# Pool memset ordering in the key and query stacks, and the scratch buffer for the second attention-block RMS pass

A Trainium2 kernel in raw Bass, reviewed for correctness before it was run.

## The reference

~~~python
import numpy as np
import jax
import jax.numpy as jnp
def _softmax(x, axis=-1):
    return jax.nn.softmax(x, axis=axis)
def _gelu(x):
    return jax.nn.gelu(x, approximate=True)
def _silu(x):
    return jax.nn.silu(x)
def _sigmoid(x):
    return jax.nn.sigmoid(x)
def _layernorm(x, axis=-1, eps=1e-05):
    m = jnp.mean(x, axis=axis, keepdims=True)
    v = jnp.var(x, axis=axis, keepdims=True)
    return (x - m) / jnp.sqrt(v + eps)
def _scatter_add(tgt, idx, src, axis=0):
    return tgt.at[idx].add(src)
def _segment_sum(src, seg, n):
    return jax.ops.segment_sum(src, seg, n)
kernel_name = 'mk_cond_seq_d4_seqx_r4_2cd273'
def setup_inputs(seed: int=0):
    np.random.seed(seed)
    _w = jnp.asarray
    def _rec_inputs():
        import jax
        import jax.numpy as jnp
        _rk = jax.random.key(seed)
        x = -0.000125 + 0.9999 * jax.random.normal(jax.random.fold_in(_rk, 1), (4, 512, 256), jnp.float32)
        _lenS = 512 - jax.random.randint(jax.random.fold_in(_rk, 7), (4,), 0, max(1, 512 // 4) + 1, jnp.int32)
        _lenS2 = 512 - jax.random.randint(jax.random.fold_in(_rk, 8), (4,), 0, max(1, 512 // 4) + 1, jnp.int32)
        cond_256 = 0.000887014 + 1.03683 * jax.random.normal(jax.random.fold_in(_rk, 11), (4, 64), jnp.float32)
        return (x, cond_256)
    x, cond_256 = _rec_inputs()
    def _L0_cond_setup():
        import jax, jax.numpy as jnp
        import numpy as np
        EPS = 1e-05
        key = jax.random.key(seed)
        k1, k2, k3, k4 = jax.random.split(key, 4)
        b, t, d, num_con = (8, 1024, 256, 64)
        return {'input': jax.random.normal(k1, (b, t, d), dtype=jnp.float32), 'convInfo': jax.random.normal(k2, (b, num_con), dtype=jnp.float32), 'weight': jnp.ones((d,), dtype=jnp.float32), 'bias': jnp.zeros((d,), dtype=jnp.float32), 'lin_w': jax.random.normal(k3, (d, num_con), dtype=jnp.float32) * (1.0 / np.sqrt(num_con)), 'lin_b': jax.random.normal(k4, (d,), dtype=jnp.float32) * 0.01}
    _L0_cond_all = _L0_cond_setup()
    _L0_cond_in = {k: v for k, v in _L0_cond_all.items() if k in ('weight', 'bias', 'lin_w', 'lin_b')}
    del _L0_cond_all
    def _L1_cond_setup():
        import jax, jax.numpy as jnp
        import numpy as np
        DIM = 256
        BN = 128
        H = 64
        DELTA_SCALE = 0.1
        key = jax.random.key(seed)
        ks = jax.random.split(key, 10)
        B, L = (16, 512)
        def init(k, shape, fan_in):
            bound = 1.0 / np.sqrt(fan_in)
            return jax.random.uniform(k, shape, jnp.float32, -bound, bound)
        return {'x': jax.random.normal(ks[0], (B, L, DIM), jnp.float32), 'h_lang': jax.random.normal(ks[1], (B, H), jnp.float32), 'Wd': init(ks[2], (BN, DIM), DIM), 'bd': init(ks[3], (BN,), DIM), 'Wu': init(ks[4], (DIM, BN), BN), 'bu': init(ks[5], (DIM,), BN), 'Wdd': init(ks[6], (BN * DIM, H), H), 'bdd': init(ks[7], (BN * DIM,), H), 'Wdu': init(ks[8], (DIM * BN, H), H), 'bdu': init(ks[9], (DIM * BN,), H)}
    _L1_cond_all = _L1_cond_setup()
    _L1_cond_in = {k: v for k, v in _L1_cond_all.items() if k in ('Wd', 'bd', 'Wu', 'bu', 'Wdd', 'bdd', 'Wdu', 'bdu')}
    del _L1_cond_all
    def _L2_cond_setup():
        import jax, jax.numpy as jnp
        import numpy as np
        EPS = 1e-06
        def act_quant(x):
            scale = 127.0 / jnp.clip(jnp.max(jnp.abs(x), axis=-1, keepdims=True), 1e-05, None)
            return jnp.clip(jnp.round(x * scale), -128.0, 127.0) / scale
        def weight_quant(w):
            scale = 1.0 / jnp.clip(jnp.mean(jnp.abs(w)), 1e-05, None)
            return jnp.clip(jnp.round(w * scale), -1.0, 1.0) / scale
        key = jax.random.key(seed)
        k0, k1, k2, k3, k4 = jax.random.split(key, 5)
        B, S, D, FF, C = (4, 1024, 256, 1024, 64)
        return {'x': jax.random.normal(k0, (B, S, D), jnp.float32), 'cond': jax.random.normal(k1, (B, C), jnp.float32), 'norm_w': jax.random.normal(k2, (D, C), jnp.float32) * 0.02, 'up_w': jax.random.normal(k3, (2 * FF, D), jnp.float32) * 0.02, 'down_w': jax.random.normal(k4, (D, FF), jnp.float32) * 0.02}
    _L2_cond_all = _L2_cond_setup()
    _L2_cond_in = {k: v for k, v in _L2_cond_all.items() if k in ('norm_w', 'up_w', 'down_w')}
    del _L2_cond_all
    def _L3_cond_setup():
        import jax, jax.numpy as jnp
        import numpy as np
        from math import sqrt
        D_MODEL = 256
        N_HEADS = 16
        D_T = 64
        D_HID = 4 * D_MODEL
        EPS = 1e-06
        def _rmsnorm(x):
            return x * jax.lax.rsqrt(jnp.mean(x * x, axis=-1, keepdims=True) + EPS)
        def _ada_rmsnorm(x, t, gamma_w, beta_w):
            gamma = (t @ gamma_w.T)[:, None, :]
            beta = (t @ beta_w.T)[:, None, :]
            return gamma * _rmsnorm(x) + beta
        def _attention(x, W_q, W_k, W_v, W_o):
            b, l, dm = x.shape
            d_head = dm // N_HEADS
            scale = sqrt(N_HEADS / dm)
            def split(y):
                return y.reshape(b, l, N_HEADS, d_head).transpose(0, 2, 1, 3)
            q = split(x @ W_q.T)
            k = split(x @ W_k.T)
            v = split(x @ W_v.T)
            attn = jax.nn.softmax(scale * jnp.einsum('bnqd,bnkd->bnqk', q, k), axis=-1)
            o = jnp.einsum('bnqk,bnkd->bnqd', attn, v)
            o = o.transpose(0, 2, 1, 3).reshape(b, l, dm)
            return o @ W_o.T
        def _swiglu(x, gate_w, hidden_w, out_w, out_b):
            return jax.nn.silu(x @ gate_w.T) * (x @ hidden_w.T) @ out_w.T + out_b
        key = jax.random.key(seed)
        ks = jax.random.split(key, 16)
        s = 0.02
        inp = {'x': jax.random.normal(ks[0], (4, 512, D_MODEL), dtype=jnp.float32), 't': jax.random.normal(ks[1], (4, D_T), dtype=jnp.float32), 'attn_gamma_w': jax.random.normal(ks[2], (D_MODEL, D_T), dtype=jnp.float32) * s, 'attn_beta_w': jax.random.normal(ks[3], (D_MODEL, D_T), dtype=jnp.float32) * s, 'W_q': jax.random.normal(ks[4], (D_MODEL, D_MODEL), dtype=jnp.float32) * s, 'W_k': jax.random.normal(ks[5], (D_MODEL, D_MODEL), dtype=jnp.float32) * s, 'W_v': jax.random.normal(ks[6], (D_MODEL, D_MODEL), dtype=jnp.float32) * s, 'W_o': jax.random.normal(ks[7], (D_MODEL, D_MODEL), dtype=jnp.float32) * s, 'attn_alpha_w': jax.random.normal(ks[8], (D_MODEL, D_T), dtype=jnp.float32) * s, 'ffn_gamma_w': jax.random.normal(ks[9], (D_MODEL, D_T), dtype=jnp.float32) * s, 'ffn_beta_w': jax.random.normal(ks[10], (D_MODEL, D_T), dtype=jnp.float32) * s, 'gate_w': jax.random.normal(ks[11], (D_HID, D_MODEL), dtype=jnp.float32) * s, 'hidden_w': jax.random.normal(ks[12], (D_HID, D_MODEL), dtype=jnp.float32) * s, 'out_w': jax.random.normal(ks[13], (D_MODEL, D_HID), dtype=jnp.float32) * s, 'out_b': jnp.zeros((D_MODEL,), dtype=jnp.float32), 'ffn_alpha_w': jax.random.normal(ks[14], (D_MODEL, D_T), dtype=jnp.float32) * s}
        return inp
    _L3_cond_all = _L3_cond_setup()
    _L3_cond_in = {k: v for k, v in _L3_cond_all.items() if k in ('attn_gamma_w', 'attn_beta_w', 'W_q', 'W_k', 'W_v', 'W_o', 'attn_alpha_w', 'ffn_gamma_w', 'ffn_beta_w', 'gate_w', 'hidden_w', 'out_w', 'out_b', 'ffn_alpha_w')}
    del _L3_cond_all
    return {'x': x, 'cond_256': cond_256, 'L0_cond_weight': _L0_cond_in['weight'], 'L0_cond_bias': _L0_cond_in['bias'], 'L0_cond_lin_w': _L0_cond_in['lin_w'], 'L0_cond_lin_b': _L0_cond_in['lin_b'], 'L1_cond_Wd': _L1_cond_in['Wd'], 'L1_cond_bd': _L1_cond_in['bd'], 'L1_cond_Wu': _L1_cond_in['Wu'], 'L1_cond_bu': _L1_cond_in['bu'], 'L1_cond_Wdd': _L1_cond_in['Wdd'], 'L1_cond_bdd': _L1_cond_in['bdd'], 'L1_cond_Wdu': _L1_cond_in['Wdu'], 'L1_cond_bdu': _L1_cond_in['bdu'], 'L2_cond_norm_w': _L2_cond_in['norm_w'], 'L2_cond_up_w': _L2_cond_in['up_w'], 'L2_cond_down_w': _L2_cond_in['down_w'], 'L3_cond_attn_gamma_w': _L3_cond_in['attn_gamma_w'], 'L3_cond_attn_beta_w': _L3_cond_in['attn_beta_w'], 'L3_cond_W_q': _L3_cond_in['W_q'], 'L3_cond_W_k': _L3_cond_in['W_k'], 'L3_cond_W_v': _L3_cond_in['W_v'], 'L3_cond_W_o': _L3_cond_in['W_o'], 'L3_cond_attn_alpha_w': _L3_cond_in['attn_alpha_w'], 'L3_cond_ffn_gamma_w': _L3_cond_in['ffn_gamma_w'], 'L3_cond_ffn_beta_w': _L3_cond_in['ffn_beta_w'], 'L3_cond_gate_w': _L3_cond_in['gate_w'], 'L3_cond_hidden_w': _L3_cond_in['hidden_w'], 'L3_cond_out_w': _L3_cond_in['out_w'], 'L3_cond_out_b': _L3_cond_in['out_b'], 'L3_cond_ffn_alpha_w': _L3_cond_in['ffn_alpha_w']}
def reference(x, cond_256, L0_cond_weight, L0_cond_bias, L0_cond_lin_w, L0_cond_lin_b, L1_cond_Wd, L1_cond_bd, L1_cond_Wu, L1_cond_bu, L1_cond_Wdd, L1_cond_bdd, L1_cond_Wdu, L1_cond_bdu, L2_cond_norm_w, L2_cond_up_w, L2_cond_down_w, L3_cond_attn_gamma_w, L3_cond_attn_beta_w, L3_cond_W_q, L3_cond_W_k, L3_cond_W_v, L3_cond_W_o, L3_cond_attn_alpha_w, L3_cond_ffn_gamma_w, L3_cond_ffn_beta_w, L3_cond_gate_w, L3_cond_hidden_w, L3_cond_out_w, L3_cond_out_b, L3_cond_ffn_alpha_w):
    import jax
    import jax.numpy as jnp
    def _L0_cond_ref(input, convInfo, weight, bias, lin_w, lin_b):
        import jax, jax.numpy as jnp
        import numpy as np
        EPS = 1e-05
        mean = jnp.mean(input, axis=-1, keepdims=True)
        var = jnp.mean(jnp.square(input - mean), axis=-1, keepdims=True)
        out = (input - mean) * jax.lax.rsqrt(var + EPS) * weight + bias
        tar_bias = jnp.tanh(convInfo @ lin_w.T + lin_b)[:, None, :]
        out = out + tar_bias
        return out * weight + bias
    def _L1_cond_ref(x, h_lang, Wd, bd, Wu, bu, Wdd, bdd, Wdu, bdu):
        import jax, jax.numpy as jnp
        import numpy as np
        DIM = 256
        BN = 128
        H = 64
        DELTA_SCALE = 0.1
        B, L, D = x.shape
        dWd = ((h_lang @ Wdd.T + bdd) * DELTA_SCALE).reshape(B, BN, D)
        dWu = ((h_lang @ Wdu.T + bdu) * DELTA_SCALE).reshape(B, D, BN)
        Wd_b = Wd + dWd
        Wu_b = Wu + dWu
        down = jax.nn.relu(jnp.einsum('bld,bnd->bln', x, Wd_b) + bd)
        up = jnp.einsum('bln,bdn->bld', down, Wu_b) + bu
        return x + up
    def _L2_cond_ref(x, cond, norm_w, up_w, down_w):
        import jax, jax.numpy as jnp
        import numpy as np
        EPS = 1e-06
        def act_quant(x):
            scale = 127.0 / jnp.clip(jnp.max(jnp.abs(x), axis=-1, keepdims=True), 1e-05, None)
            return jnp.clip(jnp.round(x * scale), -128.0, 127.0) / scale
        def weight_quant(w):
            scale = 1.0 / jnp.clip(jnp.mean(jnp.abs(w)), 1e-05, None)
            return jnp.clip(jnp.round(w * scale), -1.0, 1.0) / scale
        scale = cond @ norm_w.T + 1.0
        ms = jnp.mean(x * x, axis=-1, keepdims=True)
        h = x * (scale[:, None, :] * jax.lax.rsqrt(ms + EPS))
        u = h @ up_w.T
        val, gate = jnp.split(u, 2, axis=-1)
        h = val * jax.nn.gelu(gate, approximate=False)
        hq = h + jax.lax.stop_gradient(act_quant(h) - h)
        wq = down_w + jax.lax.stop_gradient(weight_quant(down_w) - down_w)
        y = hq @ wq.T
        return y + x
    def _L3_cond_ref(x, t, attn_gamma_w, attn_beta_w, W_q, W_k, W_v, W_o, attn_alpha_w, ffn_gamma_w, ffn_beta_w, gate_w, hidden_w, out_w, out_b, ffn_alpha_w):
        import jax, jax.numpy as jnp
        import numpy as np
        from math import sqrt
        D_MODEL = 256
        N_HEADS = 16
        D_T = 64
        D_HID = 4 * D_MODEL
        EPS = 1e-06
        def _rmsnorm(x):
            return x * jax.lax.rsqrt(jnp.mean(x * x, axis=-1, keepdims=True) + EPS)
        def _ada_rmsnorm(x, t, gamma_w, beta_w):
            gamma = (t @ gamma_w.T)[:, None, :]
            beta = (t @ beta_w.T)[:, None, :]
            return gamma * _rmsnorm(x) + beta
        def _attention(x, W_q, W_k, W_v, W_o):
            b, l, dm = x.shape
            d_head = dm // N_HEADS
            scale = sqrt(N_HEADS / dm)
            def split(y):
                return y.reshape(b, l, N_HEADS, d_head).transpose(0, 2, 1, 3)
            q = split(x @ W_q.T)
            k = split(x @ W_k.T)
            v = split(x @ W_v.T)
            attn = jax.nn.softmax(scale * jnp.einsum('bnqd,bnkd->bnqk', q, k), axis=-1)
            o = jnp.einsum('bnqk,bnkd->bnqd', attn, v)
            o = o.transpose(0, 2, 1, 3).reshape(b, l, dm)
            return o @ W_o.T
        def _swiglu(x, gate_w, hidden_w, out_w, out_b):
            return jax.nn.silu(x @ gate_w.T) * (x @ hidden_w.T) @ out_w.T + out_b
        a_alpha = (t @ attn_alpha_w.T)[:, None, :]
        x = x + a_alpha * _attention(_ada_rmsnorm(x, t, attn_gamma_w, attn_beta_w), W_q, W_k, W_v, W_o)
        f_alpha = (t @ ffn_alpha_w.T)[:, None, :]
        return x + f_alpha * _swiglu(_ada_rmsnorm(x, t, ffn_gamma_w, ffn_beta_w), gate_w, hidden_w, out_w, out_b)
    x = _L0_cond_ref(x, cond_256, L0_cond_weight, L0_cond_bias, L0_cond_lin_w, L0_cond_lin_b)
    x = _L1_cond_ref(x, cond_256, L1_cond_Wd, L1_cond_bd, L1_cond_Wu, L1_cond_bu, L1_cond_Wdd, L1_cond_bdd, L1_cond_Wdu, L1_cond_bdu)
    x = _L2_cond_ref(x, cond_256, L2_cond_norm_w, L2_cond_up_w, L2_cond_down_w)
    x = _L3_cond_ref(x, cond_256, L3_cond_attn_gamma_w, L3_cond_attn_beta_w, L3_cond_W_q, L3_cond_W_k, L3_cond_W_v, L3_cond_W_o, L3_cond_attn_alpha_w, L3_cond_ffn_gamma_w, L3_cond_ffn_beta_w, L3_cond_gate_w, L3_cond_hidden_w, L3_cond_out_w, L3_cond_out_b, L3_cond_ffn_alpha_w)
    return x
_drawn_inputs = setup_inputs
def setup_inputs(seed=0):
    import zlib
    import numpy as np
    out = dict(_drawn_inputs(seed))
    spreads = {'L0_cond_weight': (1.0, 0.2), 'L0_cond_bias': (0.0, 0.1), 'L3_cond_out_b': (0.0, 0.8)}
    factors = {'L0_cond_lin_b': 8.0,
     'L1_cond_bd': 4.247,
     'L2_cond_norm_w': 8.0,
     'L2_cond_up_w': 3.888,
     'L2_cond_down_w': 3.892,
     'L3_cond_attn_gamma_w': 8.0,
     'L3_cond_attn_beta_w': 8.0,
     'L3_cond_W_q': 8.0,
     'L3_cond_W_k': 8.0,
     'L3_cond_W_v': 8.0,
     'L3_cond_W_o': 8.0,
     'L3_cond_attn_alpha_w': 8.0,
     'L3_cond_ffn_gamma_w': 8.0,
     'L3_cond_ffn_beta_w': 8.0,
     'L3_cond_gate_w': 8.0,
     'L3_cond_hidden_w': 8.0,
     'L3_cond_out_w': 8.0,
     'L3_cond_ffn_alpha_w': 7.026}
    for name, (base, spread) in spreads.items():
        noise = np.random.default_rng([zlib.crc32(name.encode()), seed]).standard_normal(out[name].shape)
        drawn = base * np.exp(spread * noise) if base else spread * noise
        out[name] = jnp.asarray(drawn.astype(out[name].dtype))
    for name, factor in factors.items():
        out[name] = (out[name] * factor).astype(out[name].dtype)
    return out
~~~

## The kernel before

This version failed with a data race:

~~~text
RaceCondition: Serialization hazard (Pool instruction with Q7 core 0 writing SBUF partitions 96-111 then Pool instruction with Q7 core 6 writing SBUF partitions 96-111): the earlier instruction is Pool instruction #16 and engine Pool is only synchronized with Pool instructions through #14 when the current instruction issues; two Q7 cores both reading, or both writing, the same 16 SBUF partitions at the same time can corrupt data and hang the Pool engine (seen on trn2 hardware). Make the Pool engine wait for the earlier instruction's completion before it issues the current one.
Earlier instruction:
I-308 :  PL Memset out=[dt.float32@kst1_set+98304:[[1024, 2], [1, 1024]]] mode=Const constant=1065353216  update:S[keys_ones]++1
Current instruction:
I-319 :  PL Memset out=[dt.float32@act_set:[[2048, 128], [1, 2048]]] mode=Const constant=0  update:S[act_zero]++1
~~~

Parts that the change does not touch are left out, as marked.

~~~python
from contextlib import ExitStack
import concourse.bass as bass
from concourse import mybir
F32 = mybir.dt.float32
F32R = mybir.dt.float32r
BF16 = mybir.dt.bfloat16
ACT = mybir.ActivationFunctionType
ALU = mybir.AluOpType
AX = mybir.AxisListType
B, L, D = 4, 512, 256
P = 128
C = D // P
T = L // P
CND = 64
BN = 128
FF = 1024
FT = FF // P
HID = 1024
HT = HID // P
NH, DH = 16, 16
G = 4
NG = NH // G
VW = DH + 1
SCALE = 0.25
MAGIC = 12582912.0
HYP_SCALE = 0.1
KROWS = 3 * 32
SROWS = KROWS + 2
V_W, V_BIAS, V_LINB, V_BD, V_BU = 0, 2, 4, 6, 7
Q_B0, Q_S2, Q_GA, Q_BA, Q_GF, Q_BF = 0, 2, 4, 6, 8, 10
NQ = 12
HP = 8
SLOT = 2
LEAD = 5
def build(nc, x, cond_t, cond_blk, vec_w, alpha_w, vecs, out_b, hyp_base, hyp_bias, hyp_w,
          up_w, down_w, qk_w, vo_w, gh_w, out_w, out):
    ctx = ExitStack()
    with ctx:
        def sb(name, shape, dt=F32):
            return ctx.enter_context(nc.sbuf_tensor(name, shape, dt))
        def sem(name):
            return ctx.enter_context(nc.semaphore(name))
# ... lines 43 to 66 left out
        stat = sb("stat", [P, 12, T])
        SD0, RS0, SS2, SD2, RS2, AM, AMC, SQ, DQ, SS, SDN, RSN = range(12)
        wstat = sb("wstat", [P, 4])
        mx = sb("mx", [P, G * T])
# ... lines 71 to 96 left out
        dn_f = cut(3072, 512)
        squares = cut(2048, 1024, t=T, d=D)
        sg = cut(0, 1024, r=2, n=L)
        hh = cut(1024, 1024, r=2, n=L)
        x_tok = cut(4096, 1024, t=T, d=D)
        x2T = cut(5120, 1024, c=C, n=L)
        otok = cut(5120, 1024, t=T, d=D)
        x2_tok = cut(6144, 1024, t=T, d=D)
        x4_tok = x2_tok
        x3_tok = cut(7168, 1024, t=T, d=D)
        xn = cut(8192, 1024, t=T, d=D)
# ... lines 108 to 118 left out
        hyp_out = nc.dram_tensor("hyp_out", (2, 8, HP * 4 * 512), F32, kind="Internal").ap()
        psum = ctx.enter_context(nc.psum_tensor("psum", [P, 8, 512], F32))
# ... lines 121 to 127 left out
        keys_in = [sem(f"keys_in{i}") for i in range(3)]
        act_zero, keys_ones = sem("act_zero"), sem("keys_ones")
        rows_in, out_done = sem("rows_in"), sem("out_done")
        pool_ready = sem("pool_ready")
        d_held = sem("dve_held")
        chain = sem("dve_chain")
        pchain = sem("pool_chain")
        (e_prm, e_hyp, e_wsum, e_alpha, e_l0T, e_down, e_up, e_x2tok, e_vg, e_qT, e_y, e_n1T, e_qk, e_v,
         e_max, e_maxT, e_score, e_pvk, e_oT, e_onT, e_wo, e_n2T, e_gh, e_out) = [
            sem("pe_" + n) for n in ("prm hyp wsum alpha l0T down up x2tok vg qT y n1T qk v max maxT score "
                                     "pvk oT onT wo n2T gh out").split()]
        (a_tanh, a_hyp, a_whi, a_sd0, a_x1, a_dn, a_h2, a_x2tok, a_ss2, a_sd2, a_gelu, a_round, a_qT, a_ss3,
         a_sd3, a_h3, a_qk, a_v, a_mrow, a_p, a_o, a_onT, a_ss4, a_sd4, a_h4, a_silu) = [
            sem("act_" + n) for n in ("tanh hyp whi sd0 x1 dn h2 x2tok ss2 sd2 gelu round qT ss3 sd3 h3 qk v "
                                      "mrow p o onT ss4 sd4 h4 silu").split()]
        (d_const, d_wabs, d_downq, d_wlo, d_prm, d_base, d_hyp, d_batch, d_mv, d_xn, d_x1, d_dn, d_x2, d_h2,
         d_rs2, d_h, d_scale, d_q, d_x3, d_xn3, d_h3, d_qk, d_max, d_mrow, d_on, d_onT, d_x4, d_xn4, d_h4,
         d_hh, d_outs, d_hyps, d_bn, d_rs0, d_alpha, d_am, d_amc, d_dq, d_rsn, d_rden, d_wo, d_ob, d_ff) = [
            sem("dve_" + n) for n in ("const wabs downq wlo prm base hyp batch mv xn x1 dn x2 h2 rs2 h scale q "
                                      "x3 xn3 h3 qk max mrow on onT x4 xn4 h4 hh outs hyps bn rs0 alpha am amc dq rsn "
                                      "rden wo ob ff").split()]
        splits = []
        for src, dst, per in ((up_w, upw, 2 * FF), (qk_w, qkw, 2 * D), (gh_w, ghw, 2 * HID)):
            for c in range(C):
                for n in range(0, per, 512):
                    splits.append((src[:, c, n:n + 512], dst[0][:, c, n:n + 512], dst[1][:, c, n:n + 512]))
        for f in range(0, HT, 2):
            splits.append(tuple(w[:, f:f + 2, :] for w in (out_w, *outw)))
        NSPLIT = len(splits)
        NPIECE = 2 * HP
        SMALL = 8
        block = ctx.enter_context(nc.Block())
        @block.sync
        def _(sp):
            sp.dma_start(hblk[:, 0:8], cond_blk).then_inc(small_in, 16)
            sp.dma_start(condT[:, :], cond_t).then_inc(small_in, 16)
            sp.dma_start(vec[:, :], vecs).then_inc(small_in, 16)
            sp.dma_start(alphaw[:, :], alpha_w).then_inc(small_in, 16)
            sp.dma_start(outb[:, :], out_b.partition_broadcast(P)).then_inc(small_in, 16)
            sp.dma_start(alpha[:, :], hyp_base).then_inc(small_in, 16)
            sp.dma_start(stage[:, 0, :], hyp_bias).then_inc(small_in, 16)
            sp.dma_start(vow[:, :, :], vo_w).then_inc(small_in, 16)
            sp.dma_start(vecw_in, vec_w).then_inc(vecw_sem, 16)
            sp.dma_start(down_in, down_w).then_inc(down_sem, 16)
            def load_piece(n):
                m, s = n // HP, n % HP
                if n == 1:
                    sp.wait_ge(e_prm, 1)
                elif n == 2:
                    sp.wait_ge(d_downq, 1)
                elif n >= 3:
                    sp.wait_ge(e_hyp, n - 2)
                sp.dma_start(piece[:, n % 3, :, :],
                             hyp_w[m].rearrange("p (g s n) -> p g s n", g=4, s=HP)[:, :, s, :]
                             ).then_inc(piece_in[n % 3], 16)
            def load_stage(n):
                if n == 0:
                    sp.wait_ge(d_base, 1)
                if n >= 2:
                    sp.wait_ge(d_wlo, n - 1)
                src = splits[n][0]
                dst = stage[:, n % 2, :]
                if len(src.shape) == 3:
                    dst = dst.rearrange("p (a b) -> p a b", b=src.shape[2])
                sp.dma_start(dst, src).then_inc(stage_in[n % 2], 16)
            def store(h):
                m, s = h * SLOT // HP, h * SLOT % HP
                sp.wait_ge(a_hyp, SLOT * (h + 1))
                for g in range(4):
                    col = (g * HP + s) * 512
                    sp.dma_start(hyp_out[m, :, col:col + SLOT * 512],
                                 hy[32 * g:32 * g + 8, h % 2, :, :].rearrange("p s n -> p (s n)")
                                 ).then_inc(hyp_stored[h % 2], 16)
            def fetch(m):
                for hf in range(2):
                    sp.wait_ge(hyp_stored[hf], 16 * 4 * (m + 1) * HP // SLOT // 2)
                if m == 0:
                    for r in range(C):
                        sp.dma_start(hypw[:, :, r * BN:(r + 1) * BN],
                                     hyp_out[0, 4 * r:4 * r + 4, :].rearrange("b (p n) -> p b n", p=P)
                                     ).then_inc(hyp_moved, 16)
                else:
                    for r in range(2):
                        sp.dma_start(hypw[CND * r:CND * r + CND, :, D:2 * D],
                                     hyp_out[1, 4 * r:4 * r + 4, :].rearrange("b (p n) -> p b n", p=CND)
                                     ).then_inc(hyp_moved, 16)
            ns = 0
            for n in range(NPIECE):
                load_piece(n)
                if n % SLOT == 1 and n > 2 * SLOT:
                    store(n // SLOT - 2)
                if n == HP + 5:
                    fetch(0)
                while ns < min(NSPLIT, (n + 1) * NSPLIT // NPIECE):
                    load_stage(ns)
                    ns += 1
            store(NPIECE // SLOT - 2)
            store(NPIECE // SLOT - 1)
            sp.dma_start(x_tok[:, :, :], x[0:L, :].rearrange("(t p) d -> p t d", p=P)).then_inc(x_in, 16)
            fetch(1)
            def stack_q(b, g):
                if g >= 3:
                    sp.wait_ge(e_score, b * (NG * T * G) + T * G * (g - 2))
                if g == 2:
                    sp.wait_ge(act_zero, b + 1)
                for k, part in enumerate((0, 1, 0)):
                    for e in range(2):
                        src = split[32 * g + DH * e:32 * g + DH * e + DH, 4 * part:4 * part + 2, :]
                        dst = qst[g % 3][32 * k + DH * e:32 * k + DH * e + DH, e::2, :]
                        sp.dma_start(dst.bitcast(F32), src.bitcast(F32)).then_inc(queries_in[g % 3], 16)
            def batch(b, last):
                if not last:
                    sp.wait_ge(e_l0T, b * C + C)
                    sp.dma_start(x_tok[:, :, :], x[bass.ds(b * L + L, L), :].rearrange("(t p) d -> p t d", p=P)
                                 ).then_inc(x_in, 16)
                sp.wait_ge(a_qk, b * 4 + 4)
                sp.wait_ge(d_qk, b * 4 + 4)
                for g in range(NG):
                    stack_q(b, g)
                sp.wait_ge(d_outs, b * T + T)
                sp.dma_start(out[bass.ds(b * L, L), :].rearrange("(t p) d -> p t d", p=P), x4_tok[:, :, :]
                             ).then_inc(out_done, 16)
            with sp.Fori(0, B - 1) as b:
                batch(b, False)
            batch(B - 1, True)
            sp.wait_ge(out_done, 16 * B + 16)
        POOL_READY = 7
        @block.gpsimd
        def _(pool):
            pool.memset(ident[:, :], 0.0).then_inc(pchain, 1)
            pool.memset(ident16[:, :], 0.0).then_inc(pchain, 1)
            pool.wait_ge(pchain, 2)
            for m in (ident, ident16):
                pool.affine_select(out=m[:, :], in_=m[:, :], compare_op=ALU.not_equal, fill=1.0, base=0,
                                   pattern=[[-1, P]], channel_multiplier=1).then_inc(pool_ready, 1)
            for i in range(2):
                pool.memset(qst[i][:, :, :].bitcast(F32), 0.0).then_inc(pool_ready, 1)
            pool.memset(kst[2][:, :, :].bitcast(F32), 1.0).then_inc(pool_ready, 1)
            pool.memset(vals[:, :, :, :], 1.0).then_inc(pool_ready, 1)
            pool.memset(hblk[:, 8:32], 0.0).then_inc(pool_ready, 1)
            def stack_k(b, g):
                if g >= 3:
                    pool.wait_ge(e_score, b * (NG * T * G) + T * G * (g - 2))
                    pool.sem_inc(keys_free, 1)
                for k, part in enumerate((0, 0, 1)):
                    src = split[32 * g:32 * g + 32, 4 * part + 2:4 * part + 4, :]
                    pool.dma_start(kst[g % 3][32 * k:32 * k + 32, :, :].bitcast(F32), src.bitcast(F32)
                                   ).then_inc(keys_in[g % 3], 16)
            pool.wait_ge(pool_ready, POOL_READY)
            with pool.Fori(0, B) as b:
                pool.wait_ge(e_down, b + 1)
                pool.sem_inc(keys_free, 1)
                for i in range(2):
                    pool.memset(kst[i][KROWS:SROWS, :, :].bitcast(F32), 1.0).then_inc(keys_ones, 1)
                pool.wait_ge(a_qk, b * 4 + 4)
                pool.wait_ge(d_qk, b * 4 + 4)
                pool.sem_inc(keys_free, 1)
                stack_k(b, 0)
                pool.memset(qst[2][:, :, :].bitcast(F32), 0.0).then_inc(act_zero, 1)
                for g in range(1, NG):
                    stack_k(b, g)
        @block.scalar
        def _(s):
            s.wait_ge(small_in, 16 * SMALL)
            s.wait_ge(e_prm, 1)
            for c in range(C):
                s.activation(prm_all[:, :, Q_B0 + c], bank[0][:, 4 * c:4 * c + 4], ACT.Tanh,
                             bias=vec[:, V_LINB + c:V_LINB + c + 1]).then_inc(a_tanh, 1)
            def hyp(n):
                s.wait_ge(e_hyp, n + 1)
                h = n // SLOT
                if h >= 2:
                    s.wait_ge(hyp_stored[h % 2], 16 * 4 * (h // 2))
                s.activation(hy[:, h % 2, n % SLOT, :], bank[1 + n % 2], ACT.Copy,
                             scale=HYP_SCALE).then_inc(a_hyp, 1)
            def weights(n):
                s.wait_ge(stage_in[n % 2], 16 * (n // 2 + 1))
                src = stage[:, n % 2, :]
                dst = splits[n][1]
                if len(dst.shape) == 3:
                    src = src.rearrange("p (a b) -> p a b", b=dst.shape[2])
                s.activation(dst, src, ACT.Copy).then_inc(a_whi, 1)
            ns = 0
            for n in range(NPIECE):
                hyp(n)
                while ns < min(NSPLIT, (n + 1) * NSPLIT // NPIECE):
                    weights(ns)
                    ns += 1
            def affine(b, banks, done, col_s, col_b, hi, signal):
                for c in range(C):
                    s.wait_ge(done, b * C + c + 1)
                    scale = w_sq[:, c:c + 1] if col_s is None else prm[:, col_s + c:col_s + c + 1]
                    for dst in (hi[:, c, :], fT[:, c, :]):
                        s.activation(dst, banks[c], ACT.Identity, scale=scale,
                                     bias=prm[:, col_b + c:col_b + c + 1]).then_inc(signal, 1)
            def rms(b, src, ready, ss, sd, summed, rooted):
                for t in range(T):
                    s.wait_ge(ready, b * T + t + 1)
                    s.activation(squares[:, t, :], src[:, t, :], ACT.Square,
                                 accum_out=stat[:, ss, t:t + 1]).then_inc(summed, 1)
                s.wait_ge(summed, b * T + T)
                s.activation(stat[:, sd, :], stat[:, ss, :], ACT.Sqrt, scale=1.0 / D, bias=eps6).then_inc(rooted, 1)
            def deviation(f):
                s.wait_ge(d_mv, f + 1)
                s.activation(stat[:, SD0, :], mv[:, :, 1], ACT.Sqrt, bias=eps5).then_inc(a_sd0, 1)
            def front_x1(f):
                s.wait_ge(d_batch, f + 1)
                affine(f, (bank[4], bank[5]), e_l0T, None, Q_B0, x1[0], a_x1)
            def front_bottleneck(f):
                s.wait_ge(e_down, f + 1)
                for dst in (dn_s[0], dn_f):
                    s.activation(dst, bank[4], ACT.Relu, bias=vec[:, V_BD:V_BD + 1]).then_inc(a_dn, 1)
            def batch(b, last):
                for c in range(C):
                    s.wait_ge(d_x2, b * C + c + 1)
                    s.activation(act[0][:, c, :], x2T[:, c, :], ACT.Copy,
                                 scale=prm[:, Q_S2 + c:Q_S2 + c + 1]).then_inc(a_h2, 1)
                s.wait_ge(out_done, b * 16 + 16)
                for k in range(2):
                    s.wait_ge(e_x2tok, b * 2 + k + 1)
                    s.activation(x2_tok[:, 2 * k:2 * k + 2, :].rearrange("p t d -> p (t d)"), bank[5 + k],
                                 ACT.Copy).then_inc(a_x2tok, 2)
                rms(b, x2_tok, a_x2tok, SS2, SD2, a_ss2, a_sd2)
                def rounded(t):
                    s.wait_ge(d_scale, b * T + t + 1)
                    s.activation(hbuf[:, t % 2, :], hbuf[:, t % 2, :], ACT.Identity, scale=stat[:, SQ, t:t + 1],
                                 bias=magic).then_inc(a_round, 1)
                def qt(t):
                    s.wait_ge(e_qT, b * T + t + 1)
                    if t >= 2:
                        s.wait_ge(e_y, b * T + t - 1)
                    s.activation(qT8[:, t % 2, :, :].rearrange("p f n -> p (f n)"), bank[4].bitcast(BF16),
                                 ACT.Copy).then_inc(a_qT, 1)
                s.wait_ge(d_rs2, b + 1)
                for t in range(T):
                    for j in range(2):
                        n = 2 * t + j
                        s.wait_ge(e_vg, b * 8 + n + 1)
                        if n >= 2:
                            s.wait_ge(d_h, b * 8 + n - 1)
                        s.activation(gl[:, n % 2, :], bank[2 * (n % 2) + 1], ACT.Gelu,
                                     scale=stat[:, RS2, t:t + 1]).then_inc(a_gelu, 1)
                        if j == 0 and t >= 1:
                            rounded(t - 1)
                    if t >= 1:
                        qt(t - 1)
                rounded(T - 1)
                qt(T - 1)
                rms(b, x3_tok, d_x3, SS, SDN, a_ss3, a_sd3)
                affine(b, (bank[0], bank[1]), e_n1T, Q_GA, Q_BA, act[0], a_h3)
                for n in range(4):
                    s.wait_ge(e_qk, b * 4 + n + 1)
                    s.activation(qk_s[0][n], bank[2 + n], ACT.Copy, scale=SCALE if n < 2 else 1.0
                                 ).then_inc(a_qk, 1)
                for t in range(T):
                    s.wait_ge(e_v, b * T + t + 1)
                    s.activation(vals[:, t, :, 0:DH], bank[6 + t % 2][:, 0:D].rearrange("p (h d) -> p h d", h=NH),
                                 ACT.Copy).then_inc(a_v, 1)
                def maxima_out(g):
                    s.wait_ge(e_maxT, b * NG + g + 1)
                    if g >= 1:
                        s.wait_ge(rows_in, b * (NG * 32) + 32 * g)
                    s.activation(mrow[0][:, :], bank[7][0:G * T, 0:P], ACT.Copy, scale=-1.0).then_inc(a_mrow, 1)
                    s.wait_ge(a_mrow, b * NG + g + 1)
                    s.wait_ge(d_mrow, b * NG + g + 1)
                    for k in range(2):
                        dst = qst[g % 3][KROWS + k:KROWS + k + 1, :, :].rearrange("p i (t n) -> p (i t) n", t=T)
                        s.dma_start(dst.bitcast(F32), mrow[k][:, :].bitcast(F32)).then_inc(rows_in, 16)
                def heads_copy(g):
                    s.wait_ge(e_pvk, b * (NG * T) + T * (g + 1))
                    if g >= 2:
                        s.wait_ge(e_oT, b * NG + g - 1)
                    s.activation(oS[:, g % 2, :], bank[6], ACT.Copy).then_inc(a_o, 1)
                maxima_out(0)
                for g in range(NG):
                    for k in range(T * G):
                        n = g * T * G + k
                        kb, i = k // G, k % G
                        s.wait_ge(e_score, b * (NG * T * G) + n + 1)
                        if i == 0 and g * T + kb >= 2:
                            s.wait_ge(e_pvk, b * (NG * T) + g * T + kb - 1)
                        s.activation(probs[:, kb % 2, i, :], bank[4 + n % 2], ACT.Exp).then_inc(a_p, 1)
                        if k == 3 and g >= 1:
                            heads_copy(g - 1)
                        if k == 10 and g + 1 < NG:
                            maxima_out(g + 1)
                heads_copy(NG - 1)
                for c in range(C):
                    s.wait_ge(e_onT, b * C + c + 1)
                    s.activation(oT[:, c, :], bank[c], ACT.Copy).then_inc(a_onT, 1)
                rms(b, x4_tok, d_x4, SS, SDN, a_ss4, a_sd4)
                if not last:
                    deviation(b + 1)
                affine(b, (bank[4], bank[5]), e_n2T, Q_GF, Q_BF, act[0], a_h4)
                for f in range(HT):
                    s.wait_ge(e_gh, b * HT + f + 1)
                    if f >= 2:
                        s.wait_ge(d_hh, b * (3 * HT) + 3 * (f - 2) + 1)
                    s.activation(sg[:, f % 2, :], bank[2 * (f % 2)], ACT.Silu).then_inc(a_silu, 1)
                    if f == 2 and not last:
                        front_x1(b + 1)
                    if f == 4 and not last:
                        front_bottleneck(b + 1)
            deviation(0)
            front_x1(0)
            front_bottleneck(0)
            with s.Fori(0, B - 1) as b:
                batch(b, False)
            batch(B - 1, True)
        @block.vector
        def _(v):
            count = [0]
            def step(ins):
                count[0] += 1
                ins.then_inc(chain, 1)
                v.wait_ge(chain, count[0])
            v.memset(eps5, 1e-5)
            v.memset(eps6, 1e-6)
            v.memset(magic, MAGIC)
            v.memset(ones, 1.0).then_inc(d_const, 1)
            v.wait_ge(small_in, 16 * SMALL)
            v.scalar_tensor_tensor(base[:, :], stage[:, 0, :], HYP_SCALE, base[:, :], ALU.mult,
                                   ALU.add).then_inc(d_base, 1)
            v.wait_ge(down_sem, 16)
            v.tensor_reduce(wstat[:, 0:1], down_in, AX.X, ALU.add, apply_absolute_value=True).then_inc(d_wabs, 1)
            v.wait_ge(e_wsum, 1)
            step(v.tensor_scalar(wstat[:, 1:2], bank[3][:, 0:1], 1.0 / (FF * D), 1e-5, ALU.mult, ALU.max))
            step(v.reciprocal(wstat[:, 2:3], wstat[:, 1:2]))
            step(v.tensor_scalar(down_in, down_in, wstat[:, 2:3], MAGIC, ALU.mult, ALU.add))
            step(v.tensor_scalar(down_in, down_in, MAGIC, 1.0, ALU.subtract, ALU.min))
            v.tensor_scalar(downq[:, :, :].rearrange("p f d -> p (f d)"), down_in, -1.0, None,
                            ALU.max).then_inc(d_downq, 1)
            v.wait_ge(a_tanh, C)
            for c in range(C):
                w, bias = vec[:, V_W + c:V_W + c + 1], vec[:, V_BIAS + c:V_BIAS + c + 1]
                b0 = prm_all[:, :, Q_B0 + c]
                step(v.tensor_scalar(b0, b0, bias, w, ALU.add, ALU.mult))
                step(v.tensor_scalar(b0, b0, bias, None, ALU.add))
                step(v.tensor_scalar(prm_all[:, :, Q_S2 + c], bank[0][:, 4 * (C + c):4 * (C + c) + 4], 1.0, None,
                                     ALU.add))
            for k in range(8):
                v.tensor_copy(prm_all[:, :, Q_GA + k], bank[0][:, 4 * (2 * C + k):4 * (2 * C + k) + 4])
            step(v.tensor_tensor(w_sq[:, :], vec[:, V_W:V_W + C], vec[:, V_W:V_W + C], ALU.mult))
            for n in range(NSPLIT):
                v.wait_ge(a_whi, n + 1)
                src, (_, hi, lo) = stage[:, n % 2, :], splits[n]
                if len(hi.shape) == 3:
                    src = src.rearrange("p (a b) -> p a b", b=hi.shape[2])
                v.tensor_tensor(lo, src, hi, ALU.subtract).then_inc(d_wlo, 1)
            def subtract(lo, full, hi, signal):
                v.tensor_tensor(lo, full, hi, ALU.subtract).then_inc(signal, 1)
            def lo_parts(b, ready, hi, lo, signal):
                for c in range(C):
                    v.wait_ge(ready, b * (2 * C) + 2 * (c + 1))
                    subtract(lo[:, c, :], fT[:, c, :], hi[:, c, :], signal)
            def front_stats(f):
                v.wait_ge(x_in, f * 16 + 16)
                for t in range(T):
                    v.bn_stats(bn[:, t, :], x_tok[:, t, :]).then_inc(d_bn, 1)
                v.wait_ge(d_bn, f * T + T)
                v.sem_inc(d_held, 1)
                for t in range(T):
                    ins = v.bn_aggr(mv[:, t, :], bn[:, t, :])
                ins.then_inc(d_mv, 1)
            def front_params(f):
                v.tensor_copy(prm[:, :], prm_all[:, bass.ds(f, 1), :].rearrange("p o q -> p (o q)")
                              ).then_inc(d_batch, 1)
                v.wait_ge(a_sd0, f + 1)
                v.reciprocal(stat[:, RS0, :], stat[:, SD0, :]).then_inc(d_rs0, 1)
            def front_norm(f):
                v.wait_ge(d_rs0, f + 1)
                for t in range(T):
                    v.tensor_scalar(x_tok[:, t, :], x_tok[:, t, :], mv[:, t, 0:1], stat[:, RS0, t:t + 1],
                                    ALU.subtract, ALU.mult).then_inc(d_xn, 1)
            def front_weights(f):
                wb = hypw[:, bass.ds(f, 1), :].rearrange("p o n -> p (o n)")
                v.tensor_copy(hyp_s[0], wb).then_inc(d_base, 1)
                v.wait_ge(d_base, f + 2)
                subtract(hyp_s[1], wb, hyp_s[0], d_hyp)
            def front_bottleneck(f):
                v.wait_ge(a_dn, f * 2 + 2)
                subtract(dn_s[1], dn_f, dn_s[0], d_dn)
            def front_x2(f, c):
                v.wait_ge(e_up, f * C + c + 1)
                v.scalar_tensor_tensor(x2T[:, c, :], bank[5 - c], vec[:, V_BU + c:V_BU + c + 1],
                                       fT[:, c, :], ALU.add, ALU.add).then_inc(d_x2, 1)
            def batch(b, last):
                v.tensor_copy(cond_bc[:, :], condT[:, bass.ds(b, 1)].to_broadcast([CND, P])).then_inc(d_prm, 1)
                for c in range(C):
                    v.wait_ge(a_h2, b * C + c + 1)
                    v.scalar_tensor_tensor(act[1][:, c, :], x2T[:, c, :], prm[:, Q_S2 + c:Q_S2 + c + 1],
                                           act[0][:, c, :], ALU.mult, ALU.subtract).then_inc(d_h2, 1)
                v.wait_ge(e_alpha, b + 1)
                v.tensor_copy(alpha[:, :], bank[7]).then_inc(d_alpha, 1)
                v.wait_ge(d_alpha, b + 1)
                v.tensor_tensor(alpha_ob[:, :], alpha[:, D:2 * D], outb[:, :], ALU.mult)
                v.wait_ge(a_sd2, b + 1)
                v.reciprocal(stat[:, RS2, :], stat[:, SD2, :]).then_inc(d_rs2, 1)
                v.wait_ge(d_rs2, b + 1)
                def quantised(t):
                    v.wait_ge(a_round, b * T + t + 1)
                    if t >= 2:
                        v.wait_ge(e_qT, b * T + t - 1)
                    v.tensor_scalar(q16[:, t % 2, :], hbuf[:, t % 2, :], MAGIC, 127.0, ALU.subtract,
                                    ALU.min).then_inc(d_q, 1)
                def down_out(t):
                    v.wait_ge(e_y, b * T + t + 1)
                    v.wait_ge(d_dq, b * T + t + 1)
                    v.scalar_tensor_tensor(x3_tok[:, t, :], bank[5 + t % 2][:, 0:D], stat[:, DQ, t:t + 1],
                                           x2_tok[:, t, :], ALU.mult, ALU.add).then_inc(d_x3, 1)
                for t in range(T):
                    for j in range(2):
                        n = 2 * t + j
                        v.wait_ge(a_gelu, b * 8 + n + 1)
                        if t >= 2 and j == 0:
                            v.wait_ge(d_q, b * T + t - 1)
                        v.scalar_tensor_tensor(hbuf[:, t % 2, 512 * j:512 * j + 512], bank[2 * (n % 2)],
                                               stat[:, RS2, t:t + 1], gl[:, n % 2, :], ALU.mult,
                                               ALU.mult).then_inc(d_h, 1)
                        if j == 0 and t >= 1:
                            quantised(t - 1)
                    v.wait_ge(d_h, b * 8 + 2 * t + 2)
                    am, amc, sq, dq = [stat[:, k, t:t + 1] for k in (AM, AMC, SQ, DQ)]
                    v.tensor_reduce(am, hbuf[:, t % 2, :], AX.X, ALU.max, apply_absolute_value=True
                                    ).then_inc(d_am, 1)
                    v.wait_ge(d_am, b * T + t + 1)
                    v.tensor_scalar(amc, am, 1e-5, 1.0 / 127.0, ALU.max, ALU.mult).then_inc(d_amc, 1)
                    v.wait_ge(d_amc, b * T + t + 1)
                    v.reciprocal(sq, amc).then_inc(d_scale, 1)
                    v.tensor_scalar(dq, amc, wstat[:, 1:2], None, ALU.mult).then_inc(d_dq, 1)
                    if t >= 2:
                        down_out(t - 2)
                quantised(T - 1)
                down_out(T - 2)
                down_out(T - 1)
                def norm(k, src, rooted, signal):
                    v.wait_ge(rooted, b + 1)
                    v.reciprocal(stat[:, RSN, :], stat[:, SDN, :]).then_inc(d_rsn, 1)
                    v.wait_ge(d_rsn, b * 2 + k + 1)
                    for t in range(T):
                        v.tensor_scalar(xn[:, t, :], src[:, t, :], stat[:, RSN, t:t + 1], None,
                                        ALU.mult).then_inc(signal, 1)
                norm(0, x3_tok, a_sd3, d_xn3)
# ... lines 571 to 585 left out
                def heads_out(g):
# ... lines 587 to 589 left out
                    v.wait_ge(d_rden, b * NG + g + 1)
                    v.tensor_tensor(otok[:, :, G * DH * g:G * DH * (g + 1)].rearrange("p t (i w) -> p t i w", i=G),
                                    o[:, :, :, 0:DH], rden[:, :, :].unsqueeze(3).to_broadcast([P, T, G, DH]),
                                    ALU.mult).then_inc(d_on, 1)
# ... lines 594 to 608 left out
                for t in range(T):
# ... lines 610 to 612 left out
                    v.wait_ge(d_wo, b * T + t + 1)
                    v.tensor_tensor(x4_tok[:, t, :], tmpz[:, t, :], x3_tok[:, t, :], ALU.add).then_inc(d_x4, 1)
                if not last:
                    front_stats(b + 1)
                norm(1, x4_tok, a_sd4, d_xn4)
                lo_parts(b, a_h4, act[0], act[1], d_h4)
                for t in range(T):
                    v.tensor_tensor(x3_tok[:, t, :], x4_tok[:, t, :], alpha_ob[:, :], ALU.add).then_inc(d_ob, 1)
                for f in range(HT):
                    v.wait_ge(a_silu, b * HT + f + 1)
# ... lines 623 to 645 left out
                for t in range(T):
                    v.tensor_tensor(tmpz[:, t, :], bank[6 + t // 2][:, (t % 2) * D:(t % 2 + 1) * D],
                                    alpha[:, D:2 * D], ALU.mult).then_inc(d_ff, 1)
                    v.wait_ge(d_ff, b * T + t + 1)
                    v.tensor_tensor(x4_tok[:, t, :], tmpz[:, t, :], x3_tok[:, t, :], ALU.add).then_inc(d_outs, 1)
            NU = NG * G * T // 2
            v.sem_inc(out_done, 16)
# ... lines 653 to 669 left out
        def _(pe):
# ... lines 671 to 688 left out
            def product(dst, lhs, rhs, chunks, start=True, stop=True, skip=False):
# ... lines 690 to 693 left out
                return ins
            def turn(b, ready, signal, banks, src):
                for c in range(C):
                    for t in range(T):
                        if c == 0:
                            pe.wait_ge(ready, b * T + t + 1)
                        ins = pe.transpose(banks[c][:, P * t:P * t + P], src[:, t, P * c:P * c + P], ident[:, :])
                    ins.then_inc(signal, 1)
            def acts(a, c):
# ... lines 703 to 715 left out
            def batch(b, last):
# ... lines 717 to 794 left out
                def score_tile(g, kb, i):
# ... lines 796 to 798 left out
                    elif k == 0:
                        pe.wait_ge(keys_ones, b * 2 + 2)
                    if kb == 0 and i == 0:
                        pe.wait_ge(rows_in, b * (NG * 32) + 32 * (g + 1))
# ... lines 803 to 844 left out
                for c in range(C):
                    for t in range(T):
                        ins = pe.transpose(bank[c][:, P * t:P * t + P], otok[:, t, P * c:P * c + P], ident[:, :])
                    ins.then_inc(e_onT, 1)
                pe.wait_ge(a_onT, b * C + C)
                for t in range(T):
                    if t >= 2:
                        pe.wait_ge(d_x4, b * T + t - 1)
                    for c in range(C):
                        ins = pe.matmul(bank[2 + t % 2][:, 0:D], oT[:, c, P * t:P * t + P], vow[:, c, D:2 * D],
# ... lines 855 to 884 left out
            NU = NG * G * T // 2
# ... lines 886 to 892 left out
def kernel(**inputs):
# ... lines 894 to 931 left out
    args = [nc.dram_tensor(k, v.shape, mybir.dt.from_np(v.dtype), kind="ExternalInput").ap()
            for k, v in arrays.items()]
    args.append(nc.dram_tensor("out_x", (B * L, D), F32, kind="ExternalOutput").ap())
# ... lines 935 to 938 left out
~~~

## The change

The Pool engine now waits for its own two "ones" memsets on `kst[0]` and `kst[1]` before it goes on to the key stacking DMAs and the zeroing of `qst[2]`, so that two Q7 cores never write the same 16 partitions at once. The scalar engine's `rms` helper takes the buffer for its discarded squares as a parameter. The pass over `x4_tok` puts them in `otok`, which is free once the attention output has been transposed, while the two earlier passes keep `squares`.

~~~diff
--- before.py
+++ after.py
@@ -280,8 +280,9 @@
                 for i in range(2):
                     pool.memset(kst[i][KROWS:SROWS, :, :].bitcast(F32), 1.0).then_inc(keys_ones, 1)
                 pool.wait_ge(a_qk, b * 4 + 4)
                 pool.wait_ge(d_qk, b * 4 + 4)
+                pool.wait_ge(keys_ones, b * 2 + 2)
                 pool.sem_inc(keys_free, 1)
                 stack_k(b, 0)
                 pool.memset(qst[2][:, :, :].bitcast(F32), 0.0).then_inc(act_zero, 1)
                 for g in range(1, NG):
@@ -319,12 +320,12 @@
                     scale = w_sq[:, c:c + 1] if col_s is None else prm[:, col_s + c:col_s + c + 1]
                     for dst in (hi[:, c, :], fT[:, c, :]):
                         s.activation(dst, banks[c], ACT.Identity, scale=scale,
                                      bias=prm[:, col_b + c:col_b + c + 1]).then_inc(signal, 1)
-            def rms(b, src, ready, ss, sd, summed, rooted):
+            def rms(b, src, ready, ss, sd, summed, rooted, spare=squares):
                 for t in range(T):
                     s.wait_ge(ready, b * T + t + 1)
-                    s.activation(squares[:, t, :], src[:, t, :], ACT.Square,
+                    s.activation(spare[:, t, :], src[:, t, :], ACT.Square,
                                  accum_out=stat[:, ss, t:t + 1]).then_inc(summed, 1)
                 s.wait_ge(summed, b * T + T)
                 s.activation(stat[:, sd, :], stat[:, ss, :], ACT.Sqrt, scale=1.0 / D, bias=eps6).then_inc(rooted, 1)
             def deviation(f):
@@ -414,9 +415,9 @@
                 heads_copy(NG - 1)
                 for c in range(C):
                     s.wait_ge(e_onT, b * C + c + 1)
                     s.activation(oT[:, c, :], bank[c], ACT.Copy).then_inc(a_onT, 1)
-                rms(b, x4_tok, d_x4, SS, SDN, a_ss4, a_sd4)
+                rms(b, x4_tok, d_x4, SS, SDN, a_ss4, a_sd4, otok)
                 if not last:
                     deviation(b + 1)
                 affine(b, (bank[4], bank[5]), e_n2T, Q_GF, Q_BF, act[0], a_h4)
                 for f in range(HT):
~~~

## The check

The check is the build for the chip, then a run in the instruction-level simulator with its race detector on. The run must end, and the outputs must be finite and agree with the reference within bounds. The ways it can end:

A. it passes
B. a data race: two accesses to the same memory (SBUF, PSUM or DRAM) that nothing orders, a PSUM bank conflict among them
C. a semaphore race: a wait that different increments can meet, or an increment or clear that is not ordered with a wait and can change what the wait sees
D. deadlock or hang: instructions wait on each other for ever, whether the build finds the cycle, the simulator stops, or the run times out
E. NaN or inf turns up in an output or on the way
F. wrong values: finite, but they differ from the reference by more than the check allows
G. a read of memory that was never written or still holds another tile's data, or an access out of bounds
H. the build refuses the kernel: no space, an operand or instruction that the hardware rules do not allow, or a check of the builder such as low-precision accumulation
I. the chip stops the program with an error

## The review, before the run

**Reported hazard.** The earlier instruction is the memset of rows 96-97 of `kst[1]`, and the later one is the `act_set` memset, which is `qst[2]`.
- The new line `pool.wait_ge(keys_ones, b * 2 + 2)` stands before `stack_k(b, 0)` and the `qst[2]` memset.
- `keys_ones` rises only through the two memsets of each trip, giving 2, 4, 6, 8. The wait asks for 2, 4, 6, 8 and so covers both `kst[0]` and `kst[1]`.
- Pool issues both memsets before the wait, so it cannot block itself. The Trainium skill's GPSIMD page says program order alone does not hold one Q7 core back for another, so a completion wait is the right remedy.

**The same hazard across trips.** Trip b zeroes `qst[2]`, and trip b+1 writes rows 96-97 again.
- Between them stands `pool.wait_ge(e_down, b + 1)`.
- The chain runs from `act_zero` to SP (`if g == 2: sp.wait_ge(act_zero, b + 1)`), to the query DMAs, to PE consuming group 2, and then to the next batch's `e_down`.
- PE's wait on `queries_in` is not shown, but the data needs it.
- Start-up memsets are closed by `pool_ready` 7: two selects and five memsets.

**`qst[2]` over `act`.**
- The memset waits for `a_qk` and `d_qk` at 4 per batch, so the Q/K products have finished reading `act`.
- The V product is hidden. `vow` has no hi/lo split, and `affine` also fills `fT`, so V most likely reads `fT`. If it read `act`, this memset would race with it.
- Rows 96-97 are written later by the ACT-queue DMA after `e_maxT`. That is ordered after the memset if the max pass consumes the stacked queries, as the layout suggests.
- The next writer of `act` is the `a_h4` affine, after `e_n2T`, when all scores are done.

**`otok` as scratch.**
- `otok` is `cut(5120, 1024, t=T, d=D)`, the same shape as `squares`, so `spare[:, t, :]` fits.
- Its writers are the `d_on` operations and its readers are the PE transposes. The scalar engine waits for `e_onT` for both `c` before this `rms`, so `otok` is dead by then.
- The region is also `x2T`, rewritten by `front_x2(b + 1)` on the vector engine. Vector has already waited for `a_sd4` in `norm(1, ...)`. The Sqrt that raises it follows `s.wait_ge(summed, b * T + T)`, so every square has landed.
- The old `x2T` contents were consumed before `otok` was first written.
- `accum_out` is untouched, so the numerics do not change.

**Other counts.**
- `out_done` starts with 16 from `v.sem_inc`. The scalar wait of `b * 16 + 16` therefore needs the previous batch's store, and the final wait of `16 * B + 16` matches.
- `a_x2tok` rises 2 for each of two copies, giving T per batch.
- `rows_in` rises 32 per group. The next pair of DMAs is held until the previous pair has landed, and only full totals are awaited.
- `x_tok` is reloaded after `e_l0T` reaches `b * C + C`.
- `x4_tok` is overwritten by `d_outs` only after `a_sd4`, so the scalar reads are over.
- `x3_tok` is read back after a `d_ff` wait, and `d_ff` is raised by a later vector instruction.
- `fT` is rewritten by `front_x1(b + 1)` after three `e_gh` waits, which imply `d_h4` and so the end of the low-part reads.
- `prm` is rewritten for the next batch in the hidden feed-forward code. A vector `a_silu` wait there puts the write after the affine that reads it.

**Least trusted place.** The old run stopped in trip 0 at the `qst[2]` memset, so the attention tail and the next batch's overlapped front have not been exercised by that run. Much of their PE and vector code is hidden, as are several scratch aliases. A remaining alias race there is the main threat. Every visible path through the two edits closes.

Chances: A 0.62, B 0.20, C 0.03, D 0.05, E 0.01, F 0.05, G 0.02, H 0.01, I 0.01.

Forecast: A

## The result

The version passed the check.

## Why

**The reported hazard.** The failed run names two Pool memsets.
- The earlier one writes `kst1_set+98304` with pattern `[[1024, 2], [1, 1024]]`. That is 96 rows of 1024, so partitions 96 and 97 of `kst[1]`. The message gives it to Q7 core 0.
- The later one covers all 128 partitions of `act_set`, which is the `qst[2]` memset with `act_zero`. Core 6 does partitions 96-111 of it.
- The two tensors differ, but two cores write into the same 16 partitions. The waits on `a_qk` and `d_qk` did not order them, because the products behind those semaphores do not need the ones rows.

The added `pool.wait_ge(keys_ones, b * 2 + 2)` orders them. Only the two memsets per trip raise `keys_ones`, to 2, 4, 6 and 8 over the four trips, and the wait asks for exactly those totals. Both memsets come before the wait in Pool's code, so it always ends.

The old run against the new one decides this edit, since the hazard is no longer reported. By the same reading, a target of `b * 2 + 1` would leave the `kst[1]` memset open. A wait placed after the `qst[2]` memset would also be too late (both not run).

**Across trips.** The next trip's memsets of partitions 96 and 97 stand behind `pool.wait_ge(e_down, b + 1)`. The previous `qst[2]` memset reaches that point through `act_zero`, SP's query DMAs and PE's use of them. PE's wait on the query DMAs is among the lines left out, so the pass carries that link.

**The `qst[2]` memset over `act`.** It waits for `a_qk` and `d_qk` at four per batch, so the Q/K products are done. The V product's operands lie in left-out lines, and the pass shows no race there.

**`otok` as scratch.** It has the shape of `squares`, so `spare[:, t, :]` stays in bounds. Three accesses matter.
- PE's last reads of `otok` are the transposes that raise `e_onT`. The scalar engine waits `s.wait_ge(e_onT, b * C + c + 1)` for both `c` before the pass. The pass's own wait on `d_x4` points the same way, since `x4_tok` takes PE's output product, which stands behind `pe.wait_ge(a_onT, b * C + C)`. Moving the pass above that loop should therefore hang, because the loop raises `a_onT` (not run).
- The same columns are `x2T`. `front_x2` for the next batch needs PE's up product, which depends on the `front_x1(b + 1)` that the scalar engine runs at `f == 2`, after the squares pass. Vector also waits for `a_sd4` in `norm(1, ...)`. The Sqrt that raises it stands behind `s.wait_ge(summed, b * T + T)`, so all four squares have landed.
- The next writer of `otok` as `otok` is the following batch's `heads_out`.

The squares are discarded. The sums go to `stat` through `accum_out` as before, so the numbers do not change.

**Not settled.** No run has one edit without the other. Whether `squares` would have raced in the attention tail is therefore unknown, and several aliases that could tell are left out.

## On a chip

The pass covers what the simulator's race model sees. That model's message says the Q7 hazard can corrupt data and hang the Pool engine, seen on trn2 hardware, so the added wait matters there too. How this kernel's outputs come out on a chip stays open, since nothing shown is a run on a chip.

## The review in hindsight

The forecast was right. Two steps decided it. One was the count of `keys_ones` against `b * 2 + 2`. The other was the lifetime of `otok` from `e_onT` through `a_sd4` to the next `x2T` write.

One statement is not settled by the message: "The old run stopped in trip 0 at the `qst[2]` memset". The message names no trip. Counting only Pool memsets and selects from zero, nine stand before the loop (#0 to #8) and three fall in each trip. Then #16 is the `kst[1]` memset of the third trip, and #14 is the `qst[2]` memset of the second.

That fits the printed operand, though the numbering rule is not shown, and a count that takes in waits, semaphore increments or loop instructions would give another trip. Against the third trip stands the code: the same waits stand in every trip, and nothing shown says why the first two would have gone unreported. How far the old run went therefore stays open, and with it how much of the attention tail that run exercised.

The review also left unexplained why two cores meet on partitions 96-111 at all. The message shows that the memset starting at partition 96 runs on core 0, while the full-height memset uses core 6 there.

## What to carry to other kernels

When a Pool instruction that starts part-way down the partitions is followed by a full-height one, look for a completion wait between them, even if they write different tensors. The GPSIMD page of the Trainium skill states that consecutive Pool instructions are no barrier between Q7 cores. When scratch moves into a buffer that is shared under other names, check the last reader before it and the next writer after it under every name.
